# A change to a kernel

A Trainium2 kernel in raw Bass. Each change is traced through the code before it is run; then its result is given, and at the end why.

## The inputs

The reference program's inputs, by name, type and shape:

~~~text
x: float32 [2048, 512]
src: int32 [67584]
dst: int32 [67584]
edge_attr_16: float32 [67584, 16]
edge_weight: float32 [67584]
L0_gnn_Wq: float32 [512, 512]
L0_gnn_bq: float32 [512]
L0_gnn_Wk: float32 [512, 512]
L0_gnn_bk: float32 [512]
L0_gnn_Wv: float32 [512, 512]
L0_gnn_bv: float32 [512]
L0_gnn_Wo: float32 [512, 512]
L0_gnn_bo: float32 [512]
L0_gnn_We: float32 [16, 8]
L0_gnn_be: float32 [8]
L1_gnn_W1: float32 [512, 512]
L1_gnn_b1: float32 [512]
L1_gnn_W2: float32 [512, 512]
L1_gnn_b2: float32 [512]
L1_gnn_W3: float32 [512, 512]
L1_gnn_b3: float32 [512]
L2_gnn_W: float32 [512, 512]
L2_gnn_b: float32 [512]
L3_gnn_weight: float32 [512, 512]
~~~

## The kernel

This version passes the check below. Parts that the changes do not touch are left out, as marked.

~~~python
from contextlib import ExitStack
import numpy as np
import concourse.bass as bass
from concourse import mybir
from concourse.alu_op_type import AluOpType as ALU
F32, F32R, BF16 = mybir.dt.float32, mybir.dt.float32r, mybir.dt.bfloat16
I32, U32 = mybir.dt.int32, mybir.dt.uint32
ACT = mybir.ActivationFunctionType
AX = mybir.AxisListType
P = 128
N = 2048
D = 512
E = 67584
ED = 16
H = 8
HD = D // H
GN = 64
NT = N // P
# ... lines 19 to 43 stand in the diff
        self.sem, self.value, self.seen = nc.alloc_semaphore(name), 0, {}
    def of(self, instruction, by=1):
        instruction.then_inc(self.sem, by)
        self.value += by
        return self, self.value
def wait(engine, *marks):
    for mark in marks:
        if mark is None:
            continue
        if isinstance(mark, list):
            wait(engine, *mark)
            continue
        signals, value = mark
        if signals.seen.get(id(engine), 0) < value:
            engine.wait_ge(signals.sem, value)
            signals.seen[id(engine)] = value
def make_identity(nc, keep):
    made = Signals(nc, "identity")
    a = made.of(nc.gpsimd.memset(keep["ident"][:], 0.0))
    wait(nc.gpsimd, a)
    made.of(nc.gpsimd.affine_select(out=keep["ident"][:], in_=keep["ident"][:], compare_op=ALU.not_equal, fill=1.0, base=0,
                                    pattern=[[-1, P]], channel_multiplier=1))
    nc.all_engine_barrier()
def edge_prep(nc, io, keep):
    pe, dve, act, pool, sp = nc.tensor, nc.vector, nc.scalar, nc.gpsimd, nc.sync
    by_pe, by_dve, by_act, by_pool = (Signals(nc, f"prep_{x}") for x in ("pe", "dve", "act", "pool"))
    with ExitStack() as mem:
        sb = lambda *a: mem.enter_context(nc.sbuf_tensor(*a))
        ps = lambda *a: mem.enter_context(nc.psum_tensor(*a))
        attr = sb("attr", [P, EPP * ED], F32)
        rec = sb("rec", [P, EPP, FIELDS], F32)
        src_i = sb("src_i", [P, EPP], I32)
        dst_i = sb("dst_i", [P, EPP], I32)
# ... lines 77 to 94 stand in the diff
        hist_ps = ps("hist_ps", [P, 512], F32)
        misc_ps = ps("misc_ps", [P, 512], F32)
        in_src, in_dst, in_attr, in_w, in_we = (Signals(nc, f"in_{x}") for x in ("src", "dst", "attr", "w", "we"))
        got_dst = in_dst.of(sp.dma_start(dst_i[:], io["dst"].rearrange("(p j) -> p j", p=P)), 16)
        last = P - 1
# ... lines 100 to 105 left out
                got_we = in_we.of(sp.dma_start(we_diag[e * ED:(e + 1) * ED, :, e], io["L0_gnn_We"]), 16)
        got_we = in_we.of(sp.dma_start(be_row[:], io["L0_gnn_be"].unsqueeze(0).to_broadcast([P, H])), 16)
        got_attr = in_attr.of(act.dma_start(attr[:], io["edge_attr_16"].rearrange("(p j) f -> p (j f)", p=P)), 16)
        filled = by_dve.of(dve.memset(dst_next[:], N))
        wait(sp, filled)
# ... lines 111 to 150 stand in the diff
        a = by_dve.of(dve.tensor_copy(base[:, 0:1], misc_ps[0:NGRAPH, 0:1]))
        wait(dve, a)
        a = by_dve.of(dve.tensor_tensor_scan(end, ones, cnt, base[:, 0:1], ALU.mult, ALU.add))
        wait(dve, a)
        a = by_dve.of(dve.tensor_tensor(first, end, cnt, ALU.subtract))
# ... lines 156 to 170 stand in the diff
        a = by_dve.of(dve.tensor_reduce(span_max[0:NGRAPH], span_i, axis=AX.X, op=ALU.max))
        wait(dve, got_next)
        b = by_dve.of(dve.tensor_tensor(step_f[:], dst_i[:], dst_next[:], ALU.subtract))
        wait(dve, b)
# ... lines 175 to 205 stand in the diff
        by_dve.of(dve.tensor_copy(rec[:, :, 2], ew[:]))
        padded = by_dve.of(dve.memset(pad[:], -1.0))
        wait(sp, padded)
        out_rec = Signals(nc, "out_rec")
        out_rec.of(sp.dma_start(io["rec_dram"][NBLK:NBLK + 1, :], pad[:]), 16)
        nblk8 = EPP // 8
# ... lines 212 to 214 left out
        turned_free, eb_free, attr_t_free = [None, None], [None, None], [None, None]
        for i0 in range(0, nblk8, 8):
            n = min(8, nblk8 - i0)
            e = (i0 // 8) % 2
            for j0 in range(0, n, per):
                m = min(per, n - j0)
                s = (j0 // per) % 2
                wait(pe, turned_free[s])
# ... lines 223 to 228 left out
                wait(pe, turned_free[s])
# ... lines 230 to 236 left out
            eb = eb_ps[:, e, 0:n * 64].rearrange("p (b h e) -> p b e h", h=H, e=8)
            out = rec[:, i0 * 8:(i0 + n) * 8, 3:3 + H].rearrange("p (b e) h -> p b e h", e=8)
            eb_free[e] = by_dve.of(dve.tensor_tensor(out, eb, be_row[:].unsqueeze(1).unsqueeze(1).to_broadcast([P, n, 8, H]), ALU.add))
        wait(sp, eb_free[0], eb_free[1])
        wait(sp, eb_free[((nblk8 - 1) // 8) % 2])
        stored = out_rec.of(sp.dma_start(io["rec_dram"][0:NBLK, :].rearrange("(p b) r -> p (b r)", p=P),
                                         rec[:].rearrange("p j f -> p (j f)")), 16)
# ... lines 244 to 463 stand in the diff
    for t in range(NT):
        wait(dve, x_ready[t])
        mark = by_dve.of(dve.bn_stats(stats[:, 6 * t:6 * t + 6], x[:, t, :]))
    wait(dve, mark)
# ... lines 468 to 470 left out
    mark = by_dve.of(dve.tensor_scalar(rstd[:], moments[:, :, 1], LN_EPS, None, ALU.add))
# ... lines 472 to 481 left out
def attention(nc, io, keep):
    pe, dve, act, pool, sp = nc.tensor, nc.vector, nc.scalar, nc.gpsimd, nc.sync
    ident, bias, x = keep["ident"], keep["bias"], keep["x"]
    by_pe, by_dve, by_act, by_pool = (Signals(nc, f"att_{n}") for n in ("pe", "dve", "act", "pool"))
    with ExitStack() as mem:
        sb = lambda *a: mem.enter_context(nc.sbuf_tensor(*a))
        ps = lambda *a: mem.enter_context(nc.psum_tensor(*a))
# ... lines 489 to 492 left out
        h = sb("h0", [P, D], F32)
        h_t = sb("h0_t", [P, KT, 2 * P], F32)
# ... lines 495 to 501 left out
        turn_ps = ps("turn3_ps", [P, 512], F32)
# ... lines 503 to 532 left out
        slab_done = {}
# ... lines 534 to 578 left out
        def scores(slab, j):
# ... lines 580 to 582 left out
            wait(pe, *slab_done[slab], s_free[s])
# ... lines 584 to 650 left out
        for slab in range(NT // 2):
# ... lines 652 to 659 left out
        nc.all_engine_barrier()
def graph_layers(nc, io, keep):
    pe, dve, act, pool, sp = nc.tensor, nc.vector, nc.scalar, nc.gpsimd, nc.sync
    ident, count = keep["ident"], keep["count"]
    by_pe, by_dve, by_act, by_pool = (Signals(nc, f"gcn_{n}") for n in ("pe", "dve", "act", "pool"))
    GROUPS, PER = 4, NT // 4
    COLS = PER * P
    with ExitStack() as mem:
        sb = lambda *a: mem.enter_context(nc.sbuf_tensor(*a))
        ps = lambda *a: mem.enter_context(nc.psum_tensor(*a))
        g = sb("g", [P, NT, 2, D], F32R)
        h_t = sb("h_gcn_t", [P, KT, N], F32)
# ... lines 672 to 682 left out
        turn_ps, prod_ps, agg_ps = banks[:, 0:2], banks[:, 2:4], banks[:, 4:8]
# ... lines 684 to 699 left out
        def split_weights(k, got):
            wait(act, got, w_free)
# ... lines 702 to 706 left out
        def split_turned_weights(o, got):
            bank = o % 2
            wait(pe, got, turn_free[bank])
# ... lines 710 to 746 left out
        def turn_tile(t, relued, by_graph):
            nonlocal h_free
            bank = t % 2
            wait(pe, relued, turn_free[bank])
            for k in range(KT):
                mm = pe.transpose(turn_ps[:, bank, k * P:(k + 1) * P], h[:, k * P:(k + 1) * P], ident[:])
            h_free = by_pe.of(mm)
            wait(act, h_free, h_t_free)
# ... lines 755 to 762 stand in the diff
            return a
        split_n = 0
        def split_h(t, h_ready):
            nonlocal split_n, h_t_free
# ... lines 767 to 769 left out
            source = h_t[:, :, t * P:(t + 1) * P]
# ... lines 771 to 775 left out
        def product(t, h_split, w_ready, scale, bias_row):
            nonlocal w_free
            s, split_done = h_split
            hi, lo = h_parts[:, s, 0], h_parts[:, s, 1]
            wait(pe, split_done, w_ready, prod_free[s])
            passes = [(hi, k, 0) for k in range(KT)] + [(hi, k, 1) for k in range(KT)] + [(lo, k, 0) for k in range(KT)]
            for n, (part, k, z) in enumerate(passes):
                mm = pe.matmul(prod_ps[:, s], part[:, k], w_parts[:, z, k], start=n == 0, stop=n == len(passes) - 1)
            done = by_pe.of(mm)
            w_free = chunk_free[2 * s] = chunk_free[2 * s + 1] = done
            result = prod_ps[:, s]
            if bias_row is not None:
                wait(dve, done)
                done = by_dve.of(dve.tensor_tensor(result, result, bias_row, ALU.add))
            wait(act, done, g_free)
            hi, lo = g[:, t, 0], g[:, t, 1]
            if scale is None:
                a = by_act.of(act.copy(hi, result))
                wait(dve, a)
                b = by_dve.of(dve.tensor_tensor(lo, result, hi.bitcast(F32), ALU.subtract))
            else:
                a = by_act.of(act.activation(hi, result, ACT.Copy, scale=scale[:, t:t + 1]))
                wait(dve, a)
                b = by_dve.of(dve.scalar_tensor_tensor(lo, result, scale[:, t:t + 1], hi.bitcast(F32), ALU.mult, ALU.subtract))
            prod_free[s] = b
            return b
        def products(h_ready, w_ready, scale, bias_row, before=lambda t: None):
            ready, ahead = [], None
            for t in range(NT + 1):
                if t < NT:
                    before(t)
                    following = split_h(t, h_ready[t])
                if t > 0:
                    ready.append(product(t - 1, ahead, w_ready, scale, bias_row))
                ahead = following
            return ready
# ... lines 812 to 841 left out
        got = in_w.of(sp.dma_start(tiles[:], weight_view(io["L1_gnn_W1"])), 16)
# ... lines 843 to 909 left out
        for layer in range(2):
            marks = [None] * GROUPS
            def to_h_t(c, done):
                cols = slice(c * COLS, (c + 1) * COLS)
                for k in range(KT):
                    wait(dve, done[k], h_t_free)
# ... lines 916 to 957 left out
        def finish_layer1(t, b, done):
            wait(pool, x_got[b])
            a = by_pool.of(pool.tensor_tensor(tiles[:, b], tiles[:, b], b_row[:], ALU.add))
            wait(dve, done, a)
            agg_free[b] = by_dve.of(dve.scalar_tensor_tensor(tiles[:, b], agg_ps[:, b], dis1[:, t:t + 1], tiles[:, b], ALU.mult, ALU.add))
            return agg_free[b]
        h_ready, last = sums_into_x(g_ready, split_turned_weights, finish_layer1, False)
# ... lines 965 to 973 left out
        def finish_layer2(t, b, done):
            wait(act, done)
# ... lines 976 to 979 left out
        h_ready, last = sums_into_x(g_ready, split_weights, finish_layer2, True)
# ... lines 981 to 1019 left out
        for n in range(2 * NT):
            half, q = divmod(n, NT)
            split_raw(n + 2)
            wait(pe, part_ready[n], g_ready[q])
            for b in range(8):
# ... lines 1025 to 1029 left out
                if q == NT - 1 or b == 7:
                    done = by_pe.of(mm)
                if q == NT - 1:
                    t = half * 8 + b
                    slot = t % PER
                    wait(dve, done, x_all_got, *y_free[slot])
# ... lines 1036 to 1044 left out
def program(nc, io):
    io = dict(io)
    io["rec_dram"] = nc.dram_tensor("rec_dram", [NBLK + 1, REC], F32, kind="Internal").ap()
    io["weight_dram"] = nc.dram_tensor("weight_dram", [NT, P, N], F32, kind="Internal").ap()
    io["x_dram"] = nc.dram_tensor("x_dram", [N, D], F32, kind="Internal").ap()
    with ExitStack() as mem:
# ... lines 1051 to 1057 stand in the diff
        edge_prep(nc, io, keep)
        keep["count"] = sb("count", [P, NT, N], BF16)
        with ExitStack() as edges:
            keep["bias"] = edges.enter_context(nc.sbuf_tensor("bias", [P, SHI, GN], F32))
            keep["x"] = edges.enter_context(nc.sbuf_tensor("x_sb", [P, NT, D], F32))
            build_matrices(nc, io, keep)
            attention(nc, io, keep)
        graph_layers(nc, io, keep)
def kernel(**inputs):
# ... lines 1067 to 1069 left out
    arrays, io = {}, {}
    for name in INPUTS:
        a = np.ascontiguousarray(inputs[name])
        arrays[f"in_{name}"] = a
        io[name] = nc.dram_tensor(f"in_{name}", a.shape, mybir.dt.from_np(a.dtype), kind="ExternalInput").ap()
    io["out"] = nc.dram_tensor("out_x", [N, D], F32, kind="ExternalOutput").ap()
# ... lines 1076 to 1078 left out
~~~

## The check

Each version is built for the chip and then run in the instruction-level simulator with its race detector on. The run must end, and the outputs must be finite and agree with the reference within bounds. A version can fail by a data race, a semaphore race, a deadlock, NaN or inf, wrong values, a read of memory that it has not written, or a refusal by the build. The simulator fills memory that was never written with NaN and refuses most reads of bytes that still belong to an earlier tile.

## Change 1, to the kernel above

~~~diff
--- before.py
+++ after.py
@@ -19,25 +19,23 @@
 KT = D // P
 NGRAPH = N // GN
 PARTS = 3
-GROUP_DSTS = 2
-PAIRS = GN // GROUP_DSTS
-NGROUP = N // GROUP_DSTS
-GTILES = NGROUP // P
-PPT = PAIRS // GTILES
-BATCH = 16
+WHALF = P // 2
+HGRAPH = NGRAPH // 2
+NUNIT = N // 2
+GTILES = NUNIT // P
+CPT = GN // GTILES
+BATCH = HGRAPH
 NBATCH = P // BATCH
-BLK = 16
+BLK = 8
 EPP = E // P
-BPP = EPP // BLK
 NBLK = E // BLK
 FIELDS = 3 + H
 REC = FIELDS * BLK
-WIN = P // BLK
+WIN = WHALF // BLK
 SB16 = 16
 SHI = N // SB16
-CCOLS = GROUP_DSTS * NT
-BCOLS = GROUP_DSTS * SHI
-ROUNDS_MAX = E // P + 1
+CCOLS = 2 * NT
+ROUNDS_MAX = E // WHALF + 1
 LN_EPS = 1e-5
 class Signals:
     def __init__(self, nc, name):
@@ -77,18 +75,18 @@
         dst_next = sb("dst_next", [P, EPP], I32)
         step_f = sb("step_f", [P, EPP], F32)
         graph_i = sb("graph_i", [P, EPP], I32)
-        pair_i = sb("pair_i", [P, EPP], I32)
+        class_i = sb("class_i", [P, EPP], I32)
         graph_key = sb("graph_key", [P, EPP], BF16)
-        pair_key = sb("pair_key", [P, EPP], BF16)
+        class_key = sb("class_key", [P, EPP], BF16)
         ew = sb("ew", [P, EPP], F32)
         we_diag = sb("we_diag", [P, H, 8], F32)
         be_row = sb("be_row", [P, H], F32)
         attr_t = sb("attr_t", [P, 2, 512], F32)
-        iota_hist = sb("iota_hist", [P, PAIRS, 66], BF16)
-        graph_hot = sb("graph_hot", [P, 2, PAIRS, 66], BF16)
-        pair_hot = sb("pair_hot", [P, 2, PAIRS, 66], BF16)
+        iota_hist = sb("iota_hist", [P, GN, 66], BF16)
+        graph_hot = sb("graph_hot", [P, 2, NGRAPH, 66], BF16)
+        class_hot = sb("class_hot", [P, 2, GN, 66], BF16)
         pad = sb("pad", [1, REC], F32)
-        small = sb("small", [P, 640], F32)
+        small = sb("small", [P, 1024], F32)
         small_i = sb("small_i", [P, 160], I32)
         turn_ps = ps("turn_ps", [P, 2, 512], F32)
         eb_ps = ps("eb_ps", [P, 2, 512], F32)
@@ -111,40 +109,40 @@
         in_next = Signals(nc, "in_next")
         in_next.of(sp.dma_start(dst_next[0:last, :], io["dst"][1:1 + last * EPP].rearrange("(p j) -> p j", p=last)), 16)
         got_next = in_next.of(sp.dma_start(dst_next[last:P, 0:EPP - 1], io["dst"][1 + last * EPP:E].unsqueeze(0)), 16)
-        made_iota = by_pool.of(pool.iota(iota_hist[:], pattern=[[1, PAIRS], [0, 66]], base=0, channel_multiplier=0, allow_small_or_imprecise_dtypes=True))
+        made_iota = by_pool.of(pool.iota(iota_hist[:], pattern=[[1, GN], [0, 66]], base=0, channel_multiplier=0, allow_small_or_imprecise_dtypes=True))
         wait(dve, made_iota, got_dst)
         g_i = by_dve.of(dve.tensor_scalar(graph_i[:], dst_i[:], 6, None, ALU.logical_shift_right))
-        p_i = by_dve.of(dve.tensor_scalar(pair_i[:], dst_i[:], 1, PAIRS - 1, ALU.logical_shift_right, ALU.bitwise_and))
+        p_i = by_dve.of(dve.tensor_scalar(class_i[:], dst_i[:], GN - 1, None, ALU.bitwise_and))
         wait(dve, p_i)
         by_dve.of(dve.tensor_copy(graph_key[:], graph_i[:]))
-        keys = by_dve.of(dve.tensor_copy(pair_key[:], pair_i[:]))
+        keys = by_dve.of(dve.tensor_copy(class_key[:], class_i[:]))
         wait(dve, keys)
         used = [None, None]
         for c in range(EPP // 66):
             wait(dve, used[c % 2])
             cols = slice(c * 66, (c + 1) * 66)
-            bc = [P, PAIRS, 66]
-            by_dve.of(dve.tensor_tensor(graph_hot[:, c % 2], iota_hist[:], graph_key[:, cols].unsqueeze(1).to_broadcast(bc), ALU.is_equal))
-            hots = by_dve.of(dve.tensor_tensor(pair_hot[:, c % 2], iota_hist[:], pair_key[:, cols].unsqueeze(1).to_broadcast(bc), ALU.is_equal))
+            by_dve.of(dve.tensor_tensor(graph_hot[:, c % 2], iota_hist[:, 0:NGRAPH],
+                                        graph_key[:, cols].unsqueeze(1).to_broadcast([P, NGRAPH, 66]), ALU.is_equal))
+            hots = by_dve.of(dve.tensor_tensor(class_hot[:, c % 2], iota_hist[:],
+                                               class_key[:, cols].unsqueeze(1).to_broadcast([P, GN, 66]), ALU.is_equal))
             wait(pe, hots)
             for j in range(66):
-                mm = pe.matmul(hist_ps[0:NGRAPH, 0:PAIRS], graph_hot[:, c % 2, :, j], pair_hot[:, c % 2, :, j],
+                mm = pe.matmul(hist_ps[0:NGRAPH, 0:GN], graph_hot[:, c % 2, :, j], class_hot[:, c % 2, :, j],
                                start=c == 0 and j == 0, stop=c == EPP // 66 - 1 and j == 65)
             used[c % 2] = by_pe.of(mm)
-        cnt, ones, base, end, first = (small[0:NGRAPH, i * PAIRS:(i + 1) * PAIRS] for i in range(5))
-        row, viol, flag, rounds, span_max = (small[:, 160 + i:161 + i] for i in range(5))
-        low = small[:, 176:176 + PAIRS]
-        start_i, span_i = (small_i[0:NGRAPH, i * PAIRS:(i + 1) * PAIRS] for i in range(2))
-        start_f = small[0:NGRAPH, 224:224 + PAIRS]
+        cnt, ones, base, end, first, start_f = (small[0:NGRAPH, i * GN:(i + 1) * GN] for i in range(6))
+        low = small[:, 6 * GN:6 * GN + NGRAPH]
+        row, viol, flag, rounds, span_max, viol_all, span_all = (small[:, 7 * GN + i:7 * GN + i + 1] for i in range(7))
+        start_i, span_i = (small_i[0:NGRAPH, i * GN:(i + 1) * GN] for i in range(2))
         wait(dve, used[(EPP // 66 - 1) % 2])
-        a = by_dve.of(dve.tensor_copy(cnt, hist_ps[0:NGRAPH, 0:PAIRS]))
+        a = by_dve.of(dve.tensor_copy(cnt, hist_ps[0:NGRAPH, 0:GN]))
         by_dve.of(dve.memset(ones, 1.0))
         b = by_dve.of(dve.memset(low, 1.0))
         wait(dve, a, b)
         a = by_dve.of(dve.tensor_reduce(row[0:NGRAPH], cnt, axis=AX.X, op=ALU.add))
         wait(pool, b)
         lowered = by_pool.of(pool.affine_select(out=low[0:NGRAPH], in_=low[0:NGRAPH], compare_op=ALU.is_gt, fill=0.0, base=0,
-                                                pattern=[[1, PAIRS]], channel_multiplier=-1))
+                                                pattern=[[1, NGRAPH]], channel_multiplier=-1))
         wait(pe, a, lowered)
         c0 = by_pe.of(pe.matmul(misc_ps[0:NGRAPH, 0:1], low[0:NGRAPH], row[0:NGRAPH], start=True, stop=True))
         wait(dve, c0)
@@ -156,15 +154,15 @@
         wait(dve, a)
         a = by_dve.of(dve.tensor_copy(start_i, first))
         wait(dve, a)
-        a = by_dve.of(dve.tensor_scalar(start_i, start_i, 4, None, ALU.logical_shift_right))
+        a = by_dve.of(dve.tensor_scalar(start_i, start_i, 3, None, ALU.logical_shift_right))
         wait(dve, a)
         a = by_dve.of(dve.tensor_copy(start_f, start_i))
         wait(dve, a)
         a = by_dve.of(dve.scalar_tensor_tensor(first, start_f, -float(BLK), end, ALU.mult, ALU.add))
         wait(dve, a)
-        a = by_dve.of(dve.tensor_scalar(span_i, first, float(P - 1), None, ALU.add))
-        wait(dve, a)
-        a = by_dve.of(dve.tensor_scalar(span_i, span_i, 7, None, ALU.logical_shift_right))
+        a = by_dve.of(dve.tensor_scalar(span_i, first, float(WHALF - 1), None, ALU.add))
+        wait(dve, a)
+        a = by_dve.of(dve.tensor_scalar(span_i, span_i, 6, None, ALU.logical_shift_right))
         wait(dve, a)
         a = by_dve.of(dve.memset(span_max, 0.0))
         wait(dve, a)
@@ -175,31 +173,49 @@
         b = by_dve.of(dve.tensor_reduce(viol, step_f[:], axis=AX.X, op=ALU.max))
         wait(pool, a, b)
         RMAX = bass.bass_isa.ReduceOp.max
-        viol_all, span_all = small[:, 165:166], small[:, 166:167]
         by_pool.of(pool.partition_all_reduce(viol_all, viol, P, RMAX))
         alls = by_pool.of(pool.partition_all_reduce(span_all, span_max, P, RMAX))
         wait(dve, alls)
         a = by_dve.of(dve.tensor_scalar(flag, viol_all, 0.0, None, ALU.is_le))
-        b = by_dve.of(dve.tensor_scalar(rounds, span_all, 1.0, -float(E // P), ALU.max, ALU.add))
+        b = by_dve.of(dve.tensor_scalar(rounds, span_all, 1.0, -float(E // WHALF), ALU.max, ALU.add))
         wait(dve, a, b)
         a = by_dve.of(dve.tensor_tensor(rounds, rounds, flag, ALU.mult))
         b = by_dve.of(dve.tensor_scalar(start_f, start_f, flag[0:NGRAPH], None, ALU.mult))
         wait(dve, a, b)
-        keep["rounds_set"] = by_dve.of(dve.tensor_scalar(keep["rounds"][0:1, :], rounds[0:1], float(E // P), None, ALU.add))
+        keep["rounds_set"] = by_dve.of(dve.tensor_scalar(keep["rounds"][0:1, :], rounds[0:1], float(E // WHALF), None, ALU.add))
         ident = keep["ident"]
-        wait(pe, b)
-        spread = start_f.rearrange("b (t q) -> b q t", q=PPT)
-        for q in range(PPT):
-            mm = pe.matmul(misc_ps[q * NGRAPH:(q + 1) * NGRAPH, 8:8 + GTILES], ident[0:NGRAPH, 0:NGRAPH], spread[:, q, :], start=True, stop=True)
-        c0 = by_pe.of(mm)
-        blk_i = small_i[:, 64:64 + WIN]
-        blk_f = small[:, 256:256 + WIN]
+        mask = small[:, 8 * GN:9 * GN]
+        chosen = small[:, 9 * GN:10 * GN]
+        start_at = small[:, 10 * GN:10 * GN + 2 * GTILES].rearrange("p (t z) -> p t z", z=2)
+        graph_of = small[0:NGRAPH, 11 * GN:11 * GN + 2 * P].rearrange("p (z n) -> p z n", z=2)
+        m0 = by_pool.of(pool.memset(mask, 1.0))
+        wait(pool, m0)
+        m0 = by_pool.of(pool.affine_select(out=mask, in_=mask, compare_op=ALU.is_ge, fill=0.0, base=0,
+                                           pattern=[[0, GTILES], [-HGRAPH, CPT]], channel_multiplier=1))
+        wait(pool, m0)
+        masked = by_pool.of(pool.affine_select(out=mask, in_=mask, compare_op=ALU.is_ge, fill=0.0, base=HGRAPH - 1,
+                                               pattern=[[0, GTILES], [HGRAPH, CPT]], channel_multiplier=-1))
+        for z in range(2):
+            a = by_dve.of(dve.tensor_copy(graph_of[:, z].rearrange("p (c b) -> p c b", c=CPT),
+                                          ident[0:NGRAPH, z * HGRAPH:(z + 1) * HGRAPH].unsqueeze(1).to_broadcast([NGRAPH, CPT, HGRAPH])))
+        wait(pe, a, b)
+        for z in range(2):
+            mm = pe.matmul(misc_ps[:, 8 + z * GN:8 + (z + 1) * GN], graph_of[:, z], start_f, start=True, stop=True)
+        spread = by_pe.of(mm)
+        wait(dve, spread, masked)
+        for z in range(2):
+            a = by_dve.of(dve.tensor_tensor(chosen, misc_ps[:, 8 + z * GN:8 + (z + 1) * GN], mask, ALU.mult))
+            wait(dve, a)
+            a = by_dve.of(dve.tensor_reduce(start_at[:, :, z:z + 1], chosen.rearrange("p (t c) -> p t c", t=GTILES), axis=AX.X, op=ALU.add))
+            wait(dve, a)
+        blk_i = small_i[:, 2 * GN:2 * GN + WIN]
+        blk_f = small[:, 7 * GN + 16:7 * GN + 16 + WIN]
         k0 = by_pool.of(pool.iota(blk_i, pattern=[[1, WIN]], base=0, channel_multiplier=0))
-        wait(dve, k0, c0)
+        wait(dve, k0)
         a = by_dve.of(dve.tensor_copy(blk_f, blk_i))
         wait(dve, a)
-        by_dve.of(dve.tensor_tensor(keep["blocks"][:], misc_ps[:, 8:8 + GTILES].unsqueeze(2).to_broadcast([P, GTILES, WIN]),
-                                    blk_f.unsqueeze(1).to_broadcast([P, GTILES, WIN]), ALU.add))
+        by_dve.of(dve.tensor_tensor(keep["blocks"][:], start_at.unsqueeze(3).to_broadcast([P, GTILES, 2, WIN]),
+                                    blk_f.unsqueeze(1).unsqueeze(1).to_broadcast([P, GTILES, 2, WIN]), ALU.add))
         wait(dve, got_src, got_w)
         by_dve.of(dve.tensor_copy(rec[:, :, 0], src_i[:]))
         by_dve.of(dve.tensor_copy(rec[:, :, 1], dst_i[:]))
@@ -244,220 +260,240 @@
         wait(sp, stored)
         nc.all_engine_barrier()
 def build_matrices(nc, io, keep):
-    pe, dve, act, pool, sp = nc.tensor, nc.vector, nc.scalar, nc.gpsimd, nc.sync
-    ident, count, bias, blocks = keep["ident"], keep["count"], keep["bias"], keep["blocks"]
-    names = ("pe", "dve", "act", "pool", "gather", "old0", "old1", "store0", "store1")
-    signals = {}
-    for n in names:
-        signals[n] = Signals(nc, f"build_{n}")
-    nums = [signals[n].sem.num for n in names]
-    assert nums == list(range(nums[0], nums[0] + len(nums)))
-    by_pe, by_dve, by_act, by_pool = (signals[x] for x in ("pe", "dve", "act", "pool"))
-    once = Signals(nc, "build_once")
+    pool = nc.gpsimd
     with ExitStack() as mem:
         sb = lambda *a: mem.enter_context(nc.sbuf_tensor(*a))
         ps = lambda *a: mem.enter_context(nc.psum_tensor(*a))
-        gathered = sb("gathered", [P, WIN, REC], F32)
-        fields = sb("fields", [P, FIELDS, P], F32)
-        d0 = sb("d0", [P, P], F32)
-        ints = sb("ints", [P, 5, P], I32)
-        dlocal = fields[:, 1, :]
-        keys = sb("keys", [P, 2, 4, P], BF16)
-        eb_parts = sb("eb_parts", [P, 2, PARTS, H + 1, P], BF16)
-        idx_f = sb("idx_f", [P, GTILES * WIN], F32)
-        idx = sb("idx", [P, GTILES * WIN], U32)
-        iota_rep = sb("iota_rep", [P, BCOLS, BATCH], BF16)
         place = keep["x"][:].rearrange("p t d -> p (t d)").bitcast(BF16)
         n_src = 2 * P * BATCH
-        hot_src = place[:, 0:n_src].rearrange("p (z c g) -> p z c g", z=2, g=BATCH)
-        hot_eb = place[:, n_src:n_src + 2 * PARTS * H * SB16 * BATCH].rearrange("p (z h s g) -> p z h s g", z=2, s=SB16, g=BATCH)
-        hot_bias = sb("hot_bias", [P, 2, BCOLS, BATCH], BF16)
-        hot16 = sb("hot16", [P, 2, SB16, BATCH], BF16)
-        hot_cnt = sb("hot_cnt", [P, 2, CCOLS, BATCH], BF16)
-        hot_w = sb("hot_w", [P, 2, PARTS, CCOLS, BATCH], BF16)
-        w_slab = sb("w_slab", [P, P, NT], F32)
-        w_old = sb("w_old", [P, 2, 512], F32)
-        w_new = sb("w_new", [P, 2, 512], F32)
-        turn_ps = ps("turn2_ps", [P, 2, 512], F32)
-        cnt_ps = ps("cnt_ps", [P, 2, 512], F32)
-        w_ps = ps("w_ps", [P, 2, 512], F32)
-        bias_ps = ps("bias_ps", [P, 2, 512], F32)
-        once.of(pool.iota(d0[:], pattern=[[GROUP_DSTS, PPT], [GN, NGRAPH]], base=0, channel_multiplier=0, allow_small_or_imprecise_dtypes=True))
-        once.of(pool.iota(iota_rep[:], pattern=[[1, BCOLS], [0, BATCH]], base=0, channel_multiplier=0, allow_small_or_imprecise_dtypes=True))
-        once.of(dve.memset(w_old[:], 0.0))
-        once.of(dve.memset(count[:], 0.0))
-        once.of(pool.memset(bias[:], 0.0))
+        room = {
+            "gathered": sb("gathered", [P, 2 * WIN, REC], F32),
+            "fields": sb("fields", [P, FIELDS, P], F32),
+            "d0": sb("d0", [P, P], F32),
+            "ints": sb("ints", [P, 5, P], I32),
+            "keys": sb("keys", [P, 2, 4, P], BF16),
+            "eb_parts": sb("eb_parts", [P, 2, PARTS, H + 1, P], BF16),
+            "idx_f": sb("idx_f", [P, GTILES * 2 * WIN], F32),
+            "idx": sb("idx", [P, GTILES * 2 * WIN], U32),
+            "iota_rep": sb("iota_rep", [P, P, BATCH], BF16),
+            "iota_cnt": sb("iota_cnt", [P, CCOLS, BATCH], BF16),
+            "hot_src": place[:, 0:n_src].rearrange("p (z c g) -> p z c g", z=2, g=BATCH),
+            "hot_eb": place[:, n_src:n_src + 2 * PARTS * H * SB16 * BATCH].rearrange("p (z h s g) -> p z h s g", z=2, s=SB16, g=BATCH),
+            "hot_bias": sb("hot_bias", [P, 2, SHI, BATCH], BF16),
+            "hot16": sb("hot16", [P, 2, SB16, BATCH], BF16),
+            "hot_cnt": sb("hot_cnt", [P, 2, CCOLS, BATCH], BF16),
+            "hot_w": sb("hot_w", [P, 2, PARTS, CCOLS, BATCH], BF16),
+            "w_slab": sb("w_slab", [P, 2, P, NT], F32),
+            "w_old": sb("w_old", [P, 2, 512], F32),
+            "w_new": sb("w_new", [P, 2, 512], F32),
+            "turn_ps": ps("turn2_ps", [P, 2, 512], F32),
+            "cnt_ps": ps("cnt_ps", [P, 2, 512], F32),
+            "w_ps": ps("w_ps", [P, 2, 512], F32),
+            "bias_ps": ps("bias_ps", [P, 2, 512], F32),
+        }
+        once = Signals(nc, "build_once")
+        exact = {"allow_small_or_imprecise_dtypes": True}
+        for half in range(2):
+            rows = slice(half * WHALF, (half + 1) * WHALF)
+            once.of(pool.iota(room["d0"][rows], pattern=[[1, CPT], [GN, HGRAPH]], base=half * HGRAPH * GN, channel_multiplier=0, **exact))
+            once.of(pool.iota(room["iota_cnt"][rows], pattern=[[1, CCOLS], [0, BATCH]], base=-half * NT, channel_multiplier=0, **exact))
+        once.of(pool.iota(room["iota_rep"][:], pattern=[[1, P], [0, BATCH]], base=0, channel_multiplier=0, **exact))
+        names = ("pe", "dve", "act", "pool", "gather", "old0", "old1", "store0", "store1")
+        first = {n: Signals(nc, f"first_{n}") for n in names}
+        later = {n: Signals(nc, f"later_{n}") for n in names}
         nc.all_engine_barrier()
         rounds = nc.values_load(keep["rounds"][0:1, :], min_val=1, max_val=ROUNDS_MAX)
-        with nc.Fori(0, rounds) as r:
-            a = by_dve.of(dve.tensor_scalar(idx_f[:], blocks[:].rearrange("p t k -> p (t k)"), float(NBLK), None, ALU.min))
-            wait(dve, a)
-            indexed = by_dve.of(dve.tensor_copy(idx[:], idx_f[:]))
-            by_dve.of(dve.tensor_scalar(blocks[:], blocks[:], float(WIN), None, ALU.add))
-            gather_read = [None]
-            turned_free = [None, None]
-            fields_free = None
-            parts_done = [None, None]
-            parts_free = [(), ()]
-            got = [None]
-            def gather(t):
-                wait(pool, indexed, gather_read[0])
-                for k in range(WIN):
-                    g = pool.indirect_dma_start(gathered[:, k, :], None, io["rec_dram"],
-                                                bass.IndirectOffsetOnAxis(ap=idx[:, t * WIN + k:t * WIN + k + 1], axis=0))
-                    got[0] = signals["gather"].of(g, 16)
-            def prep(t):
-                nonlocal fields_free
-                s = t % 2
-                wait(pe, got[0])
-                view = gathered[:].rearrange("p k (e f) -> p f (k e)", f=FIELDS)
-                evacuated = None
-                for f0 in range(0, FIELDS, 4):
-                    n = min(4, FIELDS - f0)
-                    bank = (f0 // 4) % 2
-                    wait(pe, turned_free[bank])
-                    for f in range(n):
-                        mm = pe.transpose(turn_ps[:, bank, f * P:(f + 1) * P], view[:, f0 + f], ident[:])
-                    gather_read[0] = by_pe.of(mm)
-                    wait(act, gather_read[0], fields_free)
-                    evacuated = turned_free[bank] = by_act.of(act.copy(
-                        fields[:, f0:f0 + n, :], turn_ps[:, bank, 0:n * P].rearrange("p (f g) -> p f g", f=n)))
-                wait(dve, evacuated, *parts_free[s])
-                a = by_dve.of(dve.tensor_copy(ints[:, 0], fields[:, 0, :]))
-                b = by_dve.of(dve.scalar_tensor_tensor(dlocal, fields[:, 1, :], -float(t * PPT * GROUP_DSTS), d0[:], ALU.add, ALU.subtract))
-                wait(dve, a)
-                by_dve.of(dve.tensor_scalar(ints[:, 1], ints[:, 0], P - 1, None, ALU.bitwise_and))
-                by_dve.of(dve.tensor_scalar(ints[:, 2], ints[:, 0], 7, None, ALU.logical_shift_right))
-                by_dve.of(dve.tensor_scalar(ints[:, 3], ints[:, 0], SB16 - 1, None, ALU.bitwise_and))
-                a = by_dve.of(dve.tensor_scalar(ints[:, 4], ints[:, 0], 4, None, ALU.logical_shift_right))
-                wait(dve, a)
-                by_dve.of(dve.tensor_copy(keys[:, s, 0], ints[:, 1]))
-                by_dve.of(dve.tensor_copy(keys[:, s, 1], ints[:, 3]))
-                by_dve.of(dve.scalar_tensor_tensor(keys[:, s, 2], dlocal, float(NT), ints[:, 2], ALU.mult, ALU.add))
-                last = by_dve.of(dve.scalar_tensor_tensor(keys[:, s, 3], dlocal, float(SHI), ints[:, 4], ALU.mult, ALU.add))
-                wait(act, evacuated, *parts_free[s])
-                source = fields[:, 2:FIELDS, :]
-                p0 = by_act.of(act.copy(eb_parts[:, s, 0], source))
-                wait(dve, p0)
-                p1 = by_dve.of(dve.tensor_tensor(source, source, eb_parts[:, s, 0], ALU.subtract))
-                wait(act, p1)
-                p2 = by_act.of(act.copy(eb_parts[:, s, 1], source))
-                wait(dve, p2)
-                fields_free = by_dve.of(dve.tensor_tensor(eb_parts[:, s, 2], source, eb_parts[:, s, 1], ALU.subtract))
-                parts_done[s] = (last, p2, fields_free)
-            hot_free = [None, None]
-            ps_free = [(), ()]
-            bias_free = [None, None]
-            slab_free, slab_done = [None], [None]
-            made = {}
-            def hots(t, i):
-                n = t * NBATCH + i
-                s, ts = n % 2, t % 2
-                cols = slice(i * BATCH, (i + 1) * BATCH)
-                def key(k, c):
-                    return keys[:, ts, k, cols].unsqueeze(1).to_broadcast([P, c, BATCH])
-                wait(dve, hot_free[s], *parts_done[ts])
-                a16 = by_dve.of(dve.tensor_tensor(hot16[:, s], iota_rep[:, 0:SB16], key(1, SB16), ALU.is_equal))
-                acn = by_dve.of(dve.tensor_tensor(hot_cnt[:, s], iota_rep[:, 0:CCOLS], key(2, CCOLS), ALU.is_equal))
-                wait(pool, hot_free[s], acn, *parts_done[ts])
-                def product(eng, by, p):
-                    return by.of(eng.tensor_tensor(
-                        hot_eb[:, s, p * H:(p + 1) * H], hot16[:, s].unsqueeze(1).to_broadcast([P, H, SB16, BATCH]),
-                        eb_parts[:, ts, p, 1:1 + H, cols].unsqueeze(2).to_broadcast([P, H, SB16, BATCH]), ALU.mult))
-                w = by_pool.of(pool.tensor_tensor(
-                    hot_w[:, s], hot_cnt[:, s].unsqueeze(1).to_broadcast([P, PARTS, CCOLS, BATCH]),
-                    eb_parts[:, ts, :, 0, cols].unsqueeze(2).to_broadcast([P, PARTS, CCOLS, BATCH]), ALU.mult))
-                e2 = product(pool, by_pool, 2)
-                by_dve.of(dve.tensor_tensor(hot_src[:, s], iota_rep[:, 0:P], key(0, P), ALU.is_equal))
-                by_dve.of(dve.tensor_tensor(hot_bias[:, s], iota_rep[:], key(3, BCOLS), ALU.is_equal))
-                wait(dve, a16)
-                product(dve, by_dve, 0)
-                e1 = product(dve, by_dve, 1)
-                made[n] = (e1, e2)
-                parts_free[ts] = (e1, e2)
-            def products(n, groups):
-                s, bank = n % 2, n // 2 % 2
-                half = n % 2
-                wait(pe, *made[n], *ps_free[s])
-                if half == 0:
-                    wait(pe, bias_free[bank])
-                for g in groups:
-                    hs = hot_src[:, s, :, g]
-                    c = slice(g * CCOLS, (g + 1) * CCOLS)
-                    pe.matmul(cnt_ps[:, s, c], hs, hot_cnt[:, s, :, g], start=True, stop=True)
-                    for p in range(PARTS):
-                        pe.matmul(w_ps[:, s, c], hs, hot_w[:, s, p, :, g], start=p == 0, stop=p == PARTS - 1)
-                    for p in range(PARTS):
-                        mm = pe.matmul(bias_ps[:, bank, 0:BCOLS], hot_eb[:, s, p * H:(p + 1) * H, :, g].rearrange("p h s -> p (h s)"),
-                                       hot_bias[:, s, :, g], start=half == 0 and g == 0 and p == 0,
-                                       stop=half == 1 and g == BATCH - 1 and p == PARTS - 1)
-                hot_free[s] = by_pe.of(mm)
-            def evacuate(n):
-                s, half = n % 2, n % 2
-                pair = n // 2
-                bank = pair % 2
-                done = hot_free[s]
-                wait(dve, done)
-                half_b = slice(half * BATCH, (half + 1) * BATCH)
-                c_view = count[:].rearrange("p s (b m) -> p b m s", m=GN)[:, half_b, GROUP_DSTS * pair:GROUP_DSTS * pair + 2, :]
-                ps_view = cnt_ps[:, s].rearrange("p (b m s) -> p b m s", m=GROUP_DSTS, s=NT)
-                c1 = by_dve.of(dve.tensor_tensor(c_view, ps_view, c_view, ALU.add))
-                wait(act, done, slab_free[0])
-                w_at = (pair % 2) * GROUP_DSTS * NGRAPH + half * GROUP_DSTS * BATCH
-                c2 = by_act.of(act.copy(w_slab[:, w_at:w_at + GROUP_DSTS * BATCH, :].rearrange("p d s -> p (d s)"), w_ps[:, s]))
-                ps_free[s] = (c1, c2)
-                if half == 1:
-                    b_view = bias[:].rearrange("p i m -> p m i")[:, GROUP_DSTS * pair:GROUP_DSTS * pair + 2, :]
-                    bias_free[bank] = by_dve.of(dve.tensor_tensor(
-                        b_view, bias_ps[:, bank, 0:BCOLS].rearrange("p (m i) -> p m i", m=GROUP_DSTS), b_view, ALU.add))
-                slab_done[0] = c2
-            new_free, old_free, old_got = [None, None], [None, None], [None, None]
-            def load_old(m):
-                if m < NT * 4:
-                    wait(sp, old_free[m % 2])
-                    old_got[m % 2] = signals[f"old{m % 2}"].of(
-                        sp.dma_start(w_old[:, m % 2], io["weight_dram"][m // 4, :, m % 4 * 512:(m % 4 + 1) * 512], cond=(r > 0)), 16)
-            def weight_chunk(m):
-                q, c = divmod(m, 4)
-                bank = m % 2
-                wait(pe, slab_done[0], turned_free[bank])
-                for s1 in range(4):
-                    mm = pe.transpose(turn_ps[:, bank, s1 * P:(s1 + 1) * P], w_slab[:, :, c * 4 + s1], ident[:])
-                slab_free[0] = by_pe.of(mm)
-                wait(dve, slab_free[0], old_got[bank], new_free[bank])
-                old_free[bank] = turned_free[bank] = by_dve.of(dve.tensor_tensor(w_new[:, bank], turn_ps[:, bank], w_old[:, bank], ALU.add))
-                load_old(m + 2)
-                wait(sp, turned_free[bank])
-                new_free[bank] = signals[f"store{bank}"].of(sp.dma_start(io["weight_dram"][q, :, c * 512:(c + 1) * 512], w_new[:, bank]), 16)
-            load_old(0)
-            load_old(1)
-            gather(0)
-            prep(0)
-            gather(1)
-            hots(0, 0)
-            last = GTILES * NBATCH - 1
-            for n in range(last + 1):
-                if n < last:
-                    hots(*divmod(n + 1, NBATCH))
-                slab = n // 4 - 1 if n % 4 == 0 and n else None
-                for half in range(2):
-                    products(n, range(half * BATCH // 2, (half + 1) * BATCH // 2))
-                    if slab is not None:
-                        weight_chunk(4 * slab + 2 * half)
-                        weight_chunk(4 * slab + 2 * half + 1)
-                evacuate(n)
-                t, i = divmod(n, NBATCH)
-                if i == 3 and t + 1 < GTILES:
-                    prep(t + 1)
-                    if t + 2 < GTILES:
-                        gather(t + 2)
-            for m in range(NT * 4 - 4, NT * 4):
-                weight_chunk(m)
-            wait(sp, *((signals[x], signals[x].value) for x in ("old0", "old1", "store0", "store1")))
+        build_round(nc, io, keep, room, first, True)
+        nc.all_engine_barrier()
+        nums = [later[n].sem.num for n in names]
+        assert nums == list(range(nums[0], nums[0] + len(nums)))
+        with nc.Fori(1, rounds):
+            build_round(nc, io, keep, room, later, False)
             nc.all_engine_barrier()
             pool.dma_reset(range(nums[0], nums[-1] + 1))
             pool.sem_clear(range(nums[0], nums[-1] + 1))
             nc.all_engine_barrier()
+def build_round(nc, io, keep, room, signals, first):
+    pe, dve, act, pool, sp = nc.tensor, nc.vector, nc.scalar, nc.gpsimd, nc.sync
+    ident, count, bias, blocks = keep["ident"], keep["count"], keep["bias"], keep["blocks"]
+    by_pe, by_dve, by_act, by_pool = (signals[x] for x in ("pe", "dve", "act", "pool"))
+    gathered, fields, d0, ints, keys, eb_parts, idx_f, idx, iota_rep, iota_cnt = (
+        room[x] for x in ("gathered", "fields", "d0", "ints", "keys", "eb_parts", "idx_f", "idx", "iota_rep", "iota_cnt"))
+    hot_src, hot_eb, hot_bias, hot16, hot_cnt, hot_w = (room[x] for x in ("hot_src", "hot_eb", "hot_bias", "hot16", "hot_cnt", "hot_w"))
+    w_slab, w_old, w_new, turn_ps, cnt_ps, w_ps, bias_ps = (
+        room[x] for x in ("w_slab", "w_old", "w_new", "turn_ps", "cnt_ps", "w_ps", "bias_ps"))
+    dlocal = fields[:, 1, :]
+    a = by_dve.of(dve.tensor_scalar(idx_f[:], blocks[:].rearrange("p t z k -> p (t z k)"), float(NBLK), None, ALU.min))
+    wait(dve, a)
+    indexed = by_dve.of(dve.tensor_copy(idx[:], idx_f[:]))
+    by_dve.of(dve.tensor_scalar(blocks[:], blocks[:], float(WIN), None, ALU.add))
+    gather_read = [None]
+    turned_free = [None, None]
+    fields_free = evacuated = None
+    parts_done = [None, None]
+    parts_free = [(), ()]
+    got = [None]
+    def gather(t, blocks_from, blocks_to):
+        wait(pool, indexed, gather_read[0])
+        for k in range(blocks_from, min(blocks_to, 2 * WIN)):
+            at = t * 2 * WIN + k
+            g = pool.indirect_dma_start(gathered[:, k, :], None, io["rec_dram"],
+                                        bass.IndirectOffsetOnAxis(ap=idx[:, at:at + 1], axis=0))
+            got[0] = signals["gather"].of(g, 16)
+    def prep_fields(t):
+        nonlocal evacuated
+        wait(pe, got[0])
+        view = gathered[:].rearrange("p k (e f) -> p f (k e)", f=FIELDS)
+        for f0 in range(0, FIELDS, 4):
+            n = min(4, FIELDS - f0)
+            bank = (f0 // 4) % 2
+            wait(pe, turned_free[bank])
+            for f in range(n):
+                mm = pe.transpose(turn_ps[:, bank, f * P:(f + 1) * P], view[:, f0 + f], ident[:])
+            gather_read[0] = by_pe.of(mm)
+            wait(act, gather_read[0], fields_free)
+            evacuated = turned_free[bank] = by_act.of(act.copy(
+                fields[:, f0:f0 + n, :], turn_ps[:, bank, 0:n * P].rearrange("p (f g) -> p f g", f=n)))
+    def prep_keys(t):
+        s = t % 2
+        wait(dve, evacuated, *parts_free[s])
+        a = by_dve.of(dve.tensor_copy(ints[:, 0], fields[:, 0, :]))
+        b = by_dve.of(dve.scalar_tensor_tensor(dlocal, fields[:, 1, :], -float(t * CPT), d0[:], ALU.add, ALU.subtract))
+        wait(dve, a)
+        by_dve.of(dve.tensor_scalar(ints[:, 1], ints[:, 0], P - 1, None, ALU.bitwise_and))
+        by_dve.of(dve.tensor_scalar(ints[:, 2], ints[:, 0], 7, None, ALU.logical_shift_right))
+        by_dve.of(dve.tensor_scalar(ints[:, 3], ints[:, 0], SB16 - 1, None, ALU.bitwise_and))
+        a = by_dve.of(dve.tensor_scalar(ints[:, 4], ints[:, 0], 4, None, ALU.logical_shift_right))
+        wait(dve, a, b)
+        by_dve.of(dve.tensor_copy(keys[:, s, 0], ints[:, 1]))
+        by_dve.of(dve.tensor_copy(keys[:, s, 1], ints[:, 3]))
+        by_dve.of(dve.scalar_tensor_tensor(keys[:, s, 2], dlocal, float(P), ints[:, 2], ALU.mult, ALU.add))
+        parts_done[s] = by_dve.of(dve.scalar_tensor_tensor(keys[:, s, 3], dlocal, float(P), ints[:, 4], ALU.mult, ALU.add))
+    def prep_parts(t, p):
+        nonlocal fields_free, evacuated
+        s = t % 2
+        source = fields[:, 2:FIELDS, :]
+        if p < 2:
+            wait(act, evacuated, *parts_free[s])
+            a = by_act.of(act.copy(eb_parts[:, s, p], source))
+            wait(dve, a)
+            if p == 0:
+                evacuated = by_dve.of(dve.tensor_tensor(source, source, eb_parts[:, s, 0], ALU.subtract))
+            else:
+                fields_free = parts_done[s] = by_dve.of(dve.tensor_tensor(eb_parts[:, s, 2], source, eb_parts[:, s, 1], ALU.subtract))
+    hot_free = [None, None]
+    ps_free = [(), ()]
+    slab_free, slab_done = [None, None], [None, None]
+    made = {}
+    def hots(n):
+        t, i = divmod(n, NBATCH)
+        s, ts = n % 2, t % 2
+        cols = slice(i * BATCH, (i + 1) * BATCH)
+        def key(k, c):
+            return keys[:, ts, k, cols].unsqueeze(1).to_broadcast([P, c, BATCH])
+        wait(dve, hot_free[s], parts_done[ts])
+        a16 = by_dve.of(dve.tensor_tensor(hot16[:, s], iota_rep[:, 0:SB16], key(1, SB16), ALU.is_equal))
+        acn = by_dve.of(dve.tensor_tensor(hot_cnt[:, s], iota_cnt[:], key(2, CCOLS), ALU.is_equal))
+        wait(pool, hot_free[s], a16, parts_done[ts])
+        def product(eng, by, p, h0=0, h1=H):
+            wide = [P, h1 - h0, SB16, BATCH]
+            return by.of(eng.tensor_tensor(
+                hot_eb[:, s, p * H + h0:p * H + h1], hot16[:, s].unsqueeze(1).to_broadcast(wide),
+                eb_parts[:, ts, p, 1 + h0:1 + h1, cols].unsqueeze(2).to_broadcast(wide), ALU.mult))
+        e2 = product(pool, by_pool, 2)
+        by_dve.of(dve.tensor_tensor(hot_src[:, s], iota_rep[:], key(0, P), ALU.is_equal))
+        by_dve.of(dve.tensor_tensor(hot_bias[:, s], iota_rep[:], key(3, SHI), ALU.is_equal))
+        wait(dve, acn)
+        by_dve.of(dve.tensor_tensor(
+            hot_w[:, s], hot_cnt[:, s].unsqueeze(1).to_broadcast([P, PARTS, CCOLS, BATCH]),
+            eb_parts[:, ts, :, 0, cols].unsqueeze(2).to_broadcast([P, PARTS, CCOLS, BATCH]), ALU.mult))
+        product(dve, by_dve, 0)
+        e1 = product(dve, by_dve, 1)
+        made[n] = (e1, e2)
+        parts_free[ts] = (e1, e2)
+    def products(n, units):
+        s = n % 2
+        wait(pe, *made[n], *ps_free[s])
+        for g in units:
+            hs = hot_src[:, s, :, g]
+            c = slice(g * CCOLS, (g + 1) * CCOLS)
+            pe.matmul(cnt_ps[:, s, c], hs, hot_cnt[:, s, :, g], start=True, stop=True)
+            for p in range(PARTS):
+                pe.matmul(w_ps[:, s, c], hs, hot_w[:, s, p, :, g], start=p == 0, stop=p == PARTS - 1)
+            for p in range(PARTS):
+                mm = pe.matmul(bias_ps[:, s, 0:SHI], hot_eb[:, s, p * H:(p + 1) * H, :, g].rearrange("p h s -> p (h s)"),
+                               hot_bias[:, s, :, g], start=g == 0 and p == 0, stop=g == BATCH - 1 and p == PARTS - 1)
+        hot_free[s] = by_pe.of(mm)
+    def evacuate(n):
+        s, z = n % 2, n // 4 % 2
+        done = hot_free[s]
+        wait(act, done, slab_free[z])
+        slab = w_slab[:, z].rearrange("p (c h b) s -> p c b h s", c=4, h=2)[:, n % 4]
+        from_w = w_ps[:, s].rearrange("p (b h s) -> p b h s", b=BATCH, h=2)
+        slab_done[z] = by_act.of(act.copy(slab, from_w))
+        to_count = count[:].rearrange("p s (h b m) -> p b h s m", h=2, m=GN)[:, :, :, :, n]
+        from_count = cnt_ps[:, s].rearrange("p (b h s) -> p b h s", b=BATCH, h=2)
+        to_bias, from_bias = bias[:, :, n], bias_ps[:, s, 0:SHI]
+        if first:
+            by_act.of(act.copy(to_count, from_count))
+            ps_free[s] = (by_act.of(act.copy(to_bias, from_bias)),)
+        else:
+            wait(dve, done)
+            by_dve.of(dve.tensor_tensor(to_count, from_count, to_count, ALU.add))
+            ps_free[s] = (slab_done[z], by_dve.of(dve.tensor_tensor(to_bias, from_bias, to_bias, ALU.add)))
+    new_free, old_free, old_got = [None, None], [None, None], [None, None]
+    def load_old(m):
+        if m < NT * 4 and not first:
+            wait(sp, old_free[m % 2])
+            old_got[m % 2] = signals[f"old{m % 2}"].of(
+                sp.dma_start(w_old[:, m % 2], io["weight_dram"][m // 4, :, m % 4 * 512:(m % 4 + 1) * 512]), 16)
+    def weight_chunk(m):
+        q, c = divmod(m, 4)
+        bank = m % 2
+        wait(pe, slab_done[q % 2], turned_free[bank])
+        for s1 in range(4):
+            mm = pe.transpose(turn_ps[:, bank, s1 * P:(s1 + 1) * P], w_slab[:, q % 2, :, c * 4 + s1], ident[:])
+        slab_free[q % 2] = by_pe.of(mm)
+        if first:
+            wait(act, slab_free[q % 2], new_free[bank])
+            turned_free[bank] = by_act.of(act.copy(w_new[:, bank], turn_ps[:, bank]))
+        else:
+            wait(dve, slab_free[q % 2], old_got[bank], new_free[bank])
+            old_free[bank] = turned_free[bank] = by_dve.of(dve.tensor_tensor(w_new[:, bank], turn_ps[:, bank], w_old[:, bank], ALU.add))
+        load_old(m + 2)
+        wait(sp, turned_free[bank])
+        new_free[bank] = signals[f"store{bank}"].of(sp.dma_start(io["weight_dram"][q, :, c * 512:(c + 1) * 512], w_new[:, bank]), 16)
+    load_old(0)
+    load_old(1)
+    gather(0, 0, 2 * WIN)
+    prep_fields(0)
+    gather(1, 0, 2 * WIN)
+    prep_keys(0)
+    prep_parts(0, 0)
+    prep_parts(0, 1)
+    hots(0)
+    last = GTILES * NBATCH - 1
+    for n in range(last + 1):
+        t, i = divmod(n, NBATCH)
+        if i == 1 and t + 1 < GTILES:
+            prep_fields(t + 1)
+        if n < last:
+            hots(n + 1)
+        if t + 1 < GTILES:
+            if i == 1:
+                prep_keys(t + 1)
+            if i in (2, 3):
+                prep_parts(t + 1, i - 2)
+            if t + 2 < GTILES and i >= 2:
+                gather(t + 2, 3 * (i - 2), 3 * (i - 1))
+        products(n, range(BATCH // 2))
+        if n >= 4:
+            weight_chunk(n - 4)
+        products(n, range(BATCH // 2, BATCH))
+        evacuate(n)
+    for m in range(NT * 4 - 4, NT * 4):
+        weight_chunk(m)
+    wait(sp, *((signals[x], signals[x].value) for x in ("old0", "old1", "store0", "store1") if signals[x].value))
 def layer_norm_scales(nc, by_dve, by_act, x, x_ready, stats, rstd, shift):
     dve, act = nc.vector, nc.scalar
     moments = stats[:, 6 * NT:8 * NT].rearrange("p (t two) -> p t two", two=2)
@@ -755,8 +791,8 @@
             source = turn_ps[:, bank].rearrange("p (k n) -> p k n", k=KT)
             if by_graph:
                 for k in range(KT):
-                    out = h_t[:, k].rearrange("p (v b d) -> p v b d", b=NGRAPH, d=2)[:, :, 2 * t:2 * t + 2]
-                    a = by_act.of(act.copy(out, source[:, k].rearrange("p (b v d) -> p v b d", b=2, d=2)))
+                    out = h_t[:, k].rearrange("p (v b) -> p v b", b=NGRAPH)[:, :, 2 * t:2 * t + 2]
+                    a = by_act.of(act.copy(out, source[:, k].rearrange("p (b v) -> p v b", b=2)))
             else:
                 a = by_act.of(act.copy(h_t[:, :, t * P:(t + 1) * P], source))
             turn_free[bank] = a
@@ -1051,7 +1087,7 @@
         sb = lambda *a: mem.enter_context(nc.sbuf_tensor(*a))
         keep = {
             "ident": sb("ident", [P, P], F32),
-            "blocks": sb("blocks", [P, GTILES, WIN], F32),
+            "blocks": sb("blocks", [P, GTILES, 2, WIN], F32),
             "rounds": sb("rounds", [P, 1], I32),
         }
         make_identity(nc, keep)
~~~

### Trace

1. Hunks in order.
- Constants: WHALF=64, HGRAPH=16, NUNIT=1024, GTILES=8, CPT=8, BATCH=16, NBATCH=8, BLK=8, EPP=528, NBLK=8448, REC=88, WIN=8, SHI=128, CCOLS=32.
- edge_prep buffers: `iota_hist` and `class_hot` grow to 64 rows, `small` to 1024 columns.
- Histogram: `hist_ps[0:32, 0:64]`, new slices of `small` and `small_i`.
- Shifts 4→3 and 7→6.
- Window starts: new `mask`, `chosen`, `start_at`, `graph_of`; matmuls into `misc_ps[:, 8:136]`.
- build_matrices: round 0 is peeled off with semaphores `first_*`; the memsets of `w_old`, `count`, `bias` go; `w_slab` doubles; `iota_cnt` is new.
- build_round: prep split in three, gathers spread over i, `hot_w` moved to DVE, `bias_ps` per batch.
- turn_tile: new column order. `blocks` becomes [P,8,2,8].

2. Do the slices of `small` overlap? cnt..start_f 0–383, low 384–415, scalars 448–454, blk_f 464–471, mask 512–575, chosen 576–639, start_at 640–655, graph_of 704–959. All are disjoint and under 1024. In `small_i`: 0–127 and blk_i 128–135, under 160.

3. Window starts. `graph_of[k,z,c*16+b]` is 1 for k=z*16+b, so the matmul gives out[p,m]=start_f[z*16+p%16, m]. `mask` keeps p−16c≥0 and 15+16c−p≥0, that is c=p//16. So start_at[p,t,z] is the start of graph z*16+p%16, class t*8+p//16. This matches `d0` = c+64b+half*1024 with t*8 subtracted.
- Ordering: `wait(pe, a, b)` covers both copies and `start_f`; `wait(dve, spread, masked)` precedes the reads; each DVE step waits on `a`; the Pool chain waits on `m0` twice.
- Both matmuls have start=True in one bank, but neither accumulates, so the cleared bits cost nothing.
- DVE's earlier read of `misc_ps[0:32,0:1]` precedes `b` by waits.

4. Does build_matrices still fit in SBUF? Per partition, in bytes:
- keep: ident 512, blocks 512, rounds 4, count 65536, bias 32768, x 32768 = 132100.
- room: gathered 5632, fields 5632, d0 512, ints 2560, keys 2048, eb_parts 13824, idx_f 512, idx 512, iota_rep 4096, iota_cnt 1024, hot_bias 8192, hot16 1024, hot_cnt 2048, hot_w 6144, w_slab 16384, w_old 4096, w_new 4096 = 78336.
- Total 210436 against about 208 KiB from the Trainium skill, "SBUF — State Buffer": about 2,400 bytes spare, more than rounding 23 tensors to 32 bytes takes. The old total was about 213,400 by the same method: room differs by iota_rep −4096, iota_cnt +1024, hot_bias −8192, w_slab +8192, net −3072. The new version is smaller than one that built.
- `place` holds 4096+12288 bf16 = 32768 bytes, exactly `x`. PSUM is still 8 banks.

5. Key values in bf16. key2 = dlocal*128 + src>>7 against `iota_cnt` values 0..31 (rows 0–63) or −16..15 (rows 64–127). For dlocal=0 the key is 0..15 and lands in column s or 16+s. For dlocal=−1 it is −128..−113; for +1 it is 128 or more: no match. key3 = dlocal*128 + (0..127): for −1 it is −128..−1, exact in bf16; for +1 at least 128; no match in 0..127. Pad records hold −1: dlocal ≤ −1, ints>>4 of −1 is a huge positive number and ints>>7 is 2^25−1, so no match. Spans: start rounded down to 8, window 64 edges, rounds=ceil(span/64). The fallback, 1056 rounds of 8 blocks, covers 8448.

6. Gathers. For i=2..7: blocks 0–3, 3–6, 6–9, 9–12, 12–15, 15–min(18,16); all 16 are covered. Each waits on `gather_read[0]`, set by `prep_fields(t+1)` at i=1. `prep_fields(t+2)` at i=1 of tile t+1 waits on `got[0]`, the full count 16·16·(tiles so far). No later gather can be in flight then, since the next one waits on those transposes. t=0 gathers tile 2, t=5 tile 7, t=6 none.

7. `fields`, `ints`, `keys`.
- `prep_fields(t+1)`'s ACT copy waits on `fields_free`, the last DVE mark of prep_parts(t,1), later than the prep_keys(t) reads.
- prep_keys waits on `evacuated` and `parts_free[s]`. At t=0,i=1, s=1 is empty. At t=1,i=1, s=0 holds hots(7), the last user of slot 0.
- prep_parts(·,0) waits on the ACT mark; (·,1) waits on the DVE subtract that `evacuated` now names.
- `parts_done[s]` ends as the final DVE mark at i=3, before hots(8) at n=7. That mark follows the wait on ACT's copy of part 1.
- The `ints` rewrite in prep_keys(t+1) follows DVE's wait on `acn` in intervening hots calls. For tile 1 that is hots(0), later than prep_keys(0).

8. hots. DVE's `product` reads `hot16` after `wait(dve, acn)`, and acn exceeds a16 on the same semaphore. Pool waits on a16 and `hot_free[s]`. hots(n+1) uses slot (n+1)%2, freed by the second products(n−1) mark. PE waits on e1, later than `hot_src`, `hot_bias` and `hot_w`, and on e2.

9. PSUM in products and evacuate.
- `bias_ps[:, s]` starts at g=0,p=0 and stops at g=15,p=2, in its own bank; the transposes in between use `turn_ps`.
- First round: `ps_free[s]` is ACT's last copy, after the slab and count copies.
- Later rounds: ACT reads `w_ps`, DVE reads `cnt_ps` and `bias_ps`, which are different banks, and both marks are waited on.
- `count[..., n]` and `bias[:, :, n]` for n=0..63 cover every element, so the removed memsets are not needed. `w_old` is read only when `not first`, after `old_got`.
- The bf16 `count` is in SBUF, so the narrow write is legal. `to_count` has free dims b,h,s: three.

10. Slabs. evacuate(n) writes slab z=n//4%2, part n%4. weight_chunk(n−4) reads slab q%2 with q=n//4−1, the other slab.
- n=4: m=0 waits on slab_done[0] from evacuate(3).
- n=8: evacuate waits on slab_free[0] from m=3, issued at n=7.
- Tail: m=60..63, q=15, slab_done[1] from evacuate(63).
- `turn_ps` banks pass through `turned_free` for both users. `w_new` waits on `new_free[bank]`, one store in flight per semaphore.
- SP's final wait drains the stores, and the barrier orders `weight_dram`, `blocks` and `count` before the next round.

11. Row order. Slab q rows are (c,h,b): class 4q+c, graph h*16+b, so the global index is class*32+graph. turn_tile now writes `(v b)` with b=32, the same order. Its output steps v by 32 and b by 1, and the source is rearranged alike. The consumer of `weight_dram` in lines 981–1044 is mostly left out; a dependence there on the old pair order cannot be seen.

12. Loop and semaphores. `later_*` are allocated consecutively, so the assert holds; they start at zero and are cleared each trip. Nine more semaphores are taken, out of the 256 on the core, of which some are reserved. `nc.Fori(1, rounds)` may get an empty range; the Trainium skill does not say how the builder treats that. With about 33 edges per node plus up to 7 of offset, rounds is 1 or 2. The half-partition iotas start at partitions 0 and 64 and are followed by the barrier.

13. No fault is shown by the printed lines. The riskiest new access is DVE's read of `dlocal` and `hot16` after its own writes, closed by `wait(dve, a, b)` and `wait(dve, acn)`, along with the unset `count`, closed by the first-round `act.copy(to_count, from_count)`. What remains is the unseen consumer of `weight_dram` and the loop's possibly empty range. A pass is expected.

Verdict before the run: it passes the check (chance of passing: 72 in 100).

### Result

The version failed with a data race.

~~~text
RaceCondition: Serialization hazard (Pool instruction with Q7 core 0 writing SBUF partitions 64-79 then Pool instruction with Q7 core 4 writing SBUF partitions 64-79): the earlier instruction is Pool instruction #21 and engine Pool is only synchronized with Pool instructions through #17 when the current instruction issues; two Q7 cores both reading, or both writing, the same 16 SBUF partitions at the same time can corrupt data and hang the Pool engine (seen on trn2 hardware). Make the Pool engine wait for the earlier instruction's completion before it issues the current one.
Earlier instruction:
I-964 :  PL Iota out=[dt.bfloat16@iota_cnt_set+32768:[[512, 64], [1, 512]]] pattern=[[1, 32], [0, 16]] base=-16 channel_multiplier=0  update:S[build_once]++1
Current instruction:
I-965 :  PL Iota out=[dt.bfloat16@iota_rep_set:[[2048, 128], [1, 2048]]] pattern=[[1, 128], [0, 16]] base=0 channel_multiplier=0  update:S[build_once]++1
~~~

## Trying a fix

The message names two iotas. The earlier, Pool #21, writes `iota_cnt` from partition 64, so core 0 takes partitions 64-79, cores being counted from the operand's start. The current one writes `iota_rep` on 128 partitions, where core 4 takes 64-79. Pool is synchronized only through #17: the `half` loop adds four iotas, #18 to #21, and nothing waits on them before `iota_rep`. The barrier comes after it. The change set this off with `rows = slice(half * WHALF, (half + 1) * WHALF)`. The upper `d0` iota, #20, is exposed in the same way. A repair has to complete all four before `iota_rep` issues; waiting on the last mark of `once` does, since its count of 4 needs every one. Reordering the iotas would only reverse the same pair.

~~~diff
--- before.py
+++ after.py
@@ -297,5 +297,6 @@
             rows = slice(half * WHALF, (half + 1) * WHALF)
             once.of(pool.iota(room["d0"][rows], pattern=[[1, CPT], [GN, HGRAPH]], base=half * HGRAPH * GN, channel_multiplier=0, **exact))
-            once.of(pool.iota(room["iota_cnt"][rows], pattern=[[1, CCOLS], [0, BATCH]], base=-half * NT, channel_multiplier=0, **exact))
+            halves = once.of(pool.iota(room["iota_cnt"][rows], pattern=[[1, CCOLS], [0, BATCH]], base=-half * NT, channel_multiplier=0, **exact))
+        wait(pool, halves)
         once.of(pool.iota(room["iota_rep"][:], pattern=[[1, P], [0, BATCH]], base=0, channel_multiplier=0, **exact))
         names = ("pe", "dve", "act", "pool", "gather", "old0", "old1", "store0", "store1")
~~~

The wait for `build_once` at 4 holds `iota_rep` until #18 to #21 are complete, and its own increment is ordered after that wait. Within the loop, cores 0-3 serve both halves, so no partition changes core. Later Pool products span all partitions and follow the barrier. No space or semaphore is added. The remaining risk is a second fault in the peeled round, the loop's possibly empty range or the left-out consumers, none of which this run reached. Chance of passing: 77 in 100.

The patched version passed the check.

The run confirms that one Pool wait before `iota_rep` clears the reported hazard; the patched version was not run on a chip. The wait is a cure by real ordering. It gives up overlap between `iota_rep` and the iotas before it. The cause's "has to complete all four" is too strong: #18 and #19 keep cores 0-3 on partitions 0-63, so only #20 and #21 need it. No other printed place needs mending.

## Why change 1 failed

The deciding rule comes from the message: two Q7 cores must not both read, or both write, the same 16 partitions at once; here both write, in different tensors. The Trainium skill, "GPSIMD Engine Reference", warns that consecutive Pool instructions are no barrier between cores. Before the change, the iotas into `d0` and `iota_rep` both covered all 128 partitions, so each group kept one core. On a chip the hazard can give wrong data or a hang.

The trace in hindsight. Step 12 closed the place: "The half-partition iotas start at partitions 0 and 64 and are followed by the barrier." It covered their readers only and did not ask whether Pool writes to different tensors need order among themselves. The printed loop and the line after it show five iotas in a row, marks discarded, on partitions 0–63, 0–63, 64–127, 64–127, 0–127. That return from a start at 64 to a start at 0 was the cue.

Other slips:
- Step 4: the new total 210436 recounts, but the comparison leaves out that `idx_f`, `idx` and `blocks` each grow from 256 to 512 bytes. The net is −2560 in room and −2304 overall, so the old total was 212740, not about 213,400; that the new version is smaller and fits still stands.
- Step 13's "No fault is shown by the printed lines" is false.

To carry over. When a change adds Pool compute instructions whose operands start at different partitions, count the cores from each start. Where two of them both read, or both write, the same partitions through different cores, check that the Pool engine waits for the earlier one's completion before it issues the later one, even when the tensors differ. A barrier after the group orders only what follows it.
